# Attention score stage rebuilt: maxima and weights share PSUM tiles in 64-row half blocks, with the stage order rescheduled and the spline taps trimmed

A Trainium2 kernel in Tile, reviewed for correctness before it was run.

## The reference

~~~python
import numpy as np
import jax
import jax.numpy as jnp
def _softmax(x, axis=-1):
    return jax.nn.softmax(x, axis=axis)
def _gelu(x):
    return jax.nn.gelu(x, approximate=True)
def _silu(x):
    return jax.nn.silu(x)
def _sigmoid(x):
    return jax.nn.sigmoid(x)
def _layernorm(x, axis=-1, eps=1e-05):
    m = jnp.mean(x, axis=axis, keepdims=True)
    v = jnp.var(x, axis=axis, keepdims=True)
    return (x - m) / jnp.sqrt(v + eps)
def _scatter_add(tgt, idx, src, axis=0):
    return tgt.at[idx].add(src)
def _segment_sum(src, seg, n):
    return jax.ops.segment_sum(src, seg, n)
kernel_name = 'mk_seq_preln_d1_jaxref_r8_788ef5'
def setup_inputs(seed: int=0):
    np.random.seed(seed)
    _w = jnp.asarray
    def _L0_attn_setup():
        import jax, jax.numpy as jnp
        import numpy as np
        DIM = 256
        N_HEADS = 16
        HEAD_DIM = DIM // N_HEADS
        WINDOW = 32
        B, S = (2, 256)
        key = jax.random.key(seed)
        kx, kq, kk, kv, ko = jax.random.split(key, 5)
        bound = 1.0 / np.sqrt(DIM)
        x = jax.random.normal(kx, (B, S, DIM), dtype=jnp.float32)
        wq = jax.random.uniform(kq, (DIM, DIM), jnp.float32, -bound, bound)
        wk = jax.random.uniform(kk, (DIM, DIM), jnp.float32, -bound, bound)
        wv = jax.random.uniform(kv, (DIM, DIM), jnp.float32, -bound, bound)
        wo = jax.random.uniform(ko, (DIM, DIM), jnp.float32, -bound, bound)
        return {'x': x, 'wq': wq, 'wk': wk, 'wv': wv, 'wo': wo}
    _L0_attn_in = _L0_attn_setup()
    def _L0_ffn_setup():
        import jax, jax.numpy as jnp
        import numpy as np
        HIDDEN = 256
        INTER = 1024
        COMPRESSION = 128.9
        def _n_ctrl(out_size, in_size):
            return max(16, int(out_size * in_size / COMPRESSION))
        def _catmull_rom_grid(n_ctrl, n_samples):
            t = np.linspace(0.0, n_ctrl - 1.0, n_samples, dtype=np.float64)
            i = np.clip(np.floor(t).astype(np.int64), 0, n_ctrl - 2)
            f = (t - i).astype(np.float32)
            idx = np.stack([np.clip(i + k, 0, n_ctrl - 1) for k in (-1, 0, 1, 2)], axis=0)
            return (jnp.asarray(idx.astype(np.int32)), jnp.asarray(f))
        def spline_reconstruct(control_points, out_size, in_size):
            n = out_size * in_size
            idx, f = _catmull_rom_grid(control_points.shape[0], n)
            p0, p1, p2, p3 = (control_points[idx[0]], control_points[idx[1]], control_points[idx[2]], control_points[idx[3]])
            f2 = f * f
            f3 = f2 * f
            w = 0.5 * (2.0 * p1 + (p2 - p0) * f + (2.0 * p0 - 5.0 * p1 + 4.0 * p2 - p3) * f2 + (3.0 * p1 - p0 - 3.0 * p2 + p3) * f3)
            return w.reshape(out_size, in_size)
        key = jax.random.key(seed)
        k0, k1, k2, k3 = jax.random.split(key, 4)
        hidden_states = jax.random.normal(k0, (4, 256, HIDDEN), dtype=jnp.float32)
        gate_cp = jax.random.normal(k1, (_n_ctrl(INTER, HIDDEN),), dtype=jnp.float32) * 0.02
        up_cp = jax.random.normal(k2, (_n_ctrl(INTER, HIDDEN),), dtype=jnp.float32) * 0.02
        down_cp = jax.random.normal(k3, (_n_ctrl(HIDDEN, INTER),), dtype=jnp.float32) * 0.02
        return {'hidden_states': hidden_states, 'gate_cp': gate_cp, 'up_cp': up_cp, 'down_cp': down_cp}
    _L0_ffn_in = _L0_ffn_setup()
    _d = {'L0_attn_x': _L0_attn_in['x'], 'L0_attn_wq': _L0_attn_in['wq'], 'L0_attn_wk': _L0_attn_in['wk'], 'L0_attn_wv': _L0_attn_in['wv'], 'L0_attn_wo': _L0_attn_in['wo'], 'L0_ffn_gate_cp': _L0_ffn_in['gate_cp'], 'L0_ffn_up_cp': _L0_ffn_in['up_cp'], 'L0_ffn_down_cp': _L0_ffn_in['down_cp']}
    _x0 = _d['L0_attn_x']
    _d['L0_attn_x'] = jax.random.normal(jax.random.fold_in(jax.random.key(seed), 1), (16, 256, 256), dtype=_x0.dtype)
    del _x0
    return _d
def reference(L0_attn_x, L0_attn_wq, L0_attn_wk, L0_attn_wv, L0_attn_wo, L0_ffn_gate_cp, L0_ffn_up_cp, L0_ffn_down_cp):
    def _L0_attn_ref(x, wq, wk, wv, wo):
        import jax, jax.numpy as jnp
        import numpy as np
        DIM = 256
        N_HEADS = 16
        HEAD_DIM = DIM // N_HEADS
        WINDOW = 32
        B, S = (2, 256)
        b, s, d = x.shape
        scale = HEAD_DIM ** (-0.5)
        q = (x @ wq.T).reshape(b, s, N_HEADS, HEAD_DIM)
        k = (x @ wk.T).reshape(b, s, N_HEADS, HEAD_DIM)
        v = (x @ wv.T).reshape(b, s, N_HEADS, HEAD_DIM)
        scores = jnp.einsum('bihd,bjhd->bhij', q, k) * scale
        idx = jnp.arange(s)
        mask = idx[None, :] - idx[:, None] > WINDOW // 2
        scores = jnp.where(mask[None, None, :, :], -jnp.inf, scores)
        attn = jax.nn.softmax(scores, axis=-1)
        out = jnp.einsum('bhij,bjhd->bihd', attn, v).reshape(b, s, d)
        return out @ wo.T
    def _L0_ffn_ref(hidden_states, gate_cp, up_cp, down_cp):
        import jax, jax.numpy as jnp
        import numpy as np
        HIDDEN = 256
        INTER = 1024
        COMPRESSION = 128.9
        def _n_ctrl(out_size, in_size):
            return max(16, int(out_size * in_size / COMPRESSION))
        def _catmull_rom_grid(n_ctrl, n_samples):
            t = np.linspace(0.0, n_ctrl - 1.0, n_samples, dtype=np.float64)
            i = np.clip(np.floor(t).astype(np.int64), 0, n_ctrl - 2)
            f = (t - i).astype(np.float32)
            idx = np.stack([np.clip(i + k, 0, n_ctrl - 1) for k in (-1, 0, 1, 2)], axis=0)
            return (jnp.asarray(idx.astype(np.int32)), jnp.asarray(f))
        def spline_reconstruct(control_points, out_size, in_size):
            n = out_size * in_size
            idx, f = _catmull_rom_grid(control_points.shape[0], n)
            p0, p1, p2, p3 = (control_points[idx[0]], control_points[idx[1]], control_points[idx[2]], control_points[idx[3]])
            f2 = f * f
            f3 = f2 * f
            w = 0.5 * (2.0 * p1 + (p2 - p0) * f + (2.0 * p0 - 5.0 * p1 + 4.0 * p2 - p3) * f2 + (3.0 * p1 - p0 - 3.0 * p2 + p3) * f3)
            return w.reshape(out_size, in_size)
        gate_w = spline_reconstruct(gate_cp, INTER, HIDDEN)
        up_w = spline_reconstruct(up_cp, INTER, HIDDEN)
        down_w = spline_reconstruct(down_cp, HIDDEN, INTER)
        gate = jnp.einsum('bsh,ih->bsi', hidden_states, gate_w)
        up = jnp.einsum('bsh,ih->bsi', hidden_states, up_w)
        inter = jax.nn.silu(gate) * up
        return jnp.einsum('bsi,hi->bsh', inter, down_w)
    x = L0_attn_x
    x = x + _L0_attn_ref(_layernorm(x, axis=-1), L0_attn_wq, L0_attn_wk, L0_attn_wv, L0_attn_wo)
    x = x + _L0_ffn_ref(_layernorm(x, axis=-1), L0_ffn_gate_cp, L0_ffn_up_cp, L0_ffn_down_cp)
    return x
_drawn_inputs = setup_inputs
def setup_inputs(seed=0):
    import zlib
    import numpy as np
    out = dict(_drawn_inputs(seed))
    spreads = {}
    factors = {'L0_attn_wq': 4.059, 'L0_attn_wk': 3.93, 'L0_ffn_up_cp': 3.12, 'L0_ffn_down_cp': 3.291}
    for name, (base, spread) in spreads.items():
        noise = np.random.default_rng([zlib.crc32(name.encode()), seed]).standard_normal(out[name].shape)
        drawn = base * np.exp(spread * noise) if base else spread * noise
        out[name] = jnp.asarray(drawn.astype(out[name].dtype))
    for name, factor in factors.items():
        out[name] = (out[name] * factor).astype(out[name].dtype)
    return out
~~~

## The kernel before

This version passed the check below.

~~~python
from contextlib import ExitStack
import numpy as np
import concourse.bass as bass
import concourse.tile as tile
from concourse import mybir
from concourse.masks import make_identity
from concourse._compat import with_exitstack
F32 = mybir.dt.float32
BF16 = mybir.dt.bfloat16
AF = mybir.ActivationFunctionType
ALU = mybir.AluOpType
AX = mybir.AxisListType
PSUM = bass.MemoryType.PSUM
P = 128
B, S, DIM = 16, 256, 256
H, HD = 16, 16
G = 4
LOOK = 16
INTER = 1024
EPS = 1e-5
NEG = -1e30
NROW = 1024
NTAP = 6
N_CTRL = 2033
JB = S + LOOK - P
I1 = 96
W1 = S - I1
M0 = P - LOOK
def spline_basis():
    t = np.linspace(0.0, N_CTRL - 1.0, NROW * 256, dtype=np.float64)
    i = np.clip(np.floor(t).astype(np.int64), 0, N_CTRL - 2)
    f = (t - i).astype(np.float32).astype(np.float64).reshape(NROW, 256)
    r = np.arange(NROW)
    start = 2 * r - r // 64 - 1
    s = i.reshape(NROW, 256) - start[:, None]
    assert s.min() >= 0 and s.max() + 3 < NTAP
    f2, f3 = f * f, f * f * f
    four = (
        0.5 * (-f + 2.0 * f2 - f3),
        0.5 * (2.0 - 5.0 * f2 + 3.0 * f3),
        0.5 * (f + 4.0 * f2 - 3.0 * f3),
        0.5 * (-f2 + f3),
    )
    out = np.zeros((NROW, NTAP, 256), np.float32)
    rr, cc = np.meshgrid(r, np.arange(256), indexing="ij")
    for j, v in enumerate(four):
        out[rr, s + j, cc] = v
    return out
class InOrder:
    def __init__(self, tc, engine):
        self.tc, self.engine = tc, engine
    def __getattr__(self, name):
        fn = getattr(self.engine, name)
        def call(*args, **kwargs):
            return self.tc.keep_in_program_order(fn(*args, **kwargs))
        return call
@with_exitstack
def block_kernel(
    ctx: ExitStack,
    tc: tile.TileContext,
    x: bass.AP,
    wqT: bass.AP,
    wkT: bass.AP,
    wvT: bass.AP,
    woT: bass.AP,
    cps: bass.AP,
    basis: bass.AP,
    out: bass.AP,
):
    nc = tc.nc
    pe, dve, act, pool, sp = (
        InOrder(tc, e) for e in (nc.tensor, nc.vector, nc.scalar, nc.gpsimd, nc.sync)
    )
    const = ctx.enter_context(tc.tile_pool(name="const", bufs=1))
    sb = ctx.enter_context(tc.tile_pool(name="sb", bufs=2))
    sb1 = ctx.enter_context(tc.tile_pool(name="sb1", bufs=1))
    sb3 = ctx.enter_context(tc.tile_pool(name="sb3", bufs=3))
    sb6 = ctx.enter_context(tc.tile_pool(name="sb6", bufs=6))
    sbx = ctx.enter_context(tc.tile_pool(name="sbx", bufs=12))
    dr = ctx.enter_context(tc.tile_pool(name="dr", bufs=2, space=bass.MemoryType.DRAM))
    ps_s = ctx.enter_context(tc.tile_pool(name="ps_s", bufs=2, space=PSUM))
    ps_f = ctx.enter_context(tc.tile_pool(name="ps_f", bufs=2, space=PSUM))
    ps_m = ctx.enter_context(tc.tile_pool(name="ps_m", bufs=2, space=PSUM))
    xs = {}
    def load_x(b, engine):
        xs[b] = sbx.tile([P, 2, DIM], F32, tag="x", name=f"x{b}")
        engine.dma_start(xs[b], x[b].rearrange("(c p) d -> p c d", p=P))
    bases = {}
    def load_basis(tt):
        bases[tt] = sb3.tile([P, NTAP, 256], F32, tag="basis", name=f"basis{tt}")
        act.dma_start(bases[tt], basis[tt * P : (tt + 1) * P])
    load_x(0, sp)
    w_in = {}
    for nm, src in (("q", wqT), ("k", wkT), ("v", wvT), ("o", woT)):
        t = const.tile([P, 2, DIM], F32, tag=f"w{nm}", name=f"w{nm}")
        act.dma_start(t, src.rearrange("(kc p) o -> p kc o", p=P))
        w_in[nm] = t
    cpw = const.tile([P, NROW // P, NTAP * 3], F32, tag="cpw", name="cpw")
    sp.dma_start(cpw, cps)
    load_x(1, sp)
    for tt in range(3):
        load_basis(tt)
    load_x(2, sp)
    ident = const.tile([P, P], F32, tag="ident", name="ident")
    make_identity(nc, ident)
    neghalf = const.tile([P, 2], F32, tag="neghalf", name="neghalf")
    pool.memset(neghalf, -0.5)
    mask0 = const.tile([P, JB], F32, tag="mask0", name="mask0")
    mask1 = const.tile([P, S], F32, tag="mask1", name="mask1")
    masks = (mask0, mask1)
    NQK = 3
    qks = [
        const.tile([P, 2, G, S], F32, tag=f"qk{i}", name=f"qk{i}") for i in range(NQK)
    ]
    vs = [
        const.tile([P, 2, H, 32], F32, tag=f"v{i}", name=f"v{i}") for i in range(NQK)
    ]
    ident2 = const.tile([P, 64], F32, tag="ident2", name="ident2")
    def constants():
        dve.tensor_tensor(ident2, ident[:, 0:64], ident[:, 64:128], ALU.add)
        for t, n, first in ((mask0, JB, 0), (mask1, S, P)):
            pool.memset(t, 0.0)
            pool.affine_select(
                out=t, in_=t, compare_op=ALU.is_ge, fill=NEG, base=first + LOOK,
                pattern=[[-1, n]], channel_multiplier=1,
            )
        for t in qks:
            pool.memset(t[:, 1], -1.0)
        for t in vs:
            pool.memset(t, 0.0)
            pool.memset(t[:, :, :, HD : HD + 1], 1.0)
    gateT = const.tile([P, 2, INTER], F32, tag="gateT", name="gateT")
    upT = const.tile([P, 2, INTER], F32, tag="upT", name="upT")
    downT = const.tile([P, 8, DIM], F32, tag="downT", name="downT")
    xns, xnTs, mxs, aus, aos, recs, x2s, x2Ts = ({} for _ in range(8))
    es, inters, pgs = {}, {}, {}
    def layernorm(b, nm):
        src = xs[b]
        stats = sb.tile([P, 2, 6], F32, tag="stats", name=f"stats{nm}{b}")
        mv = sb.tile([P, 2, 2], F32, tag="mv", name=f"mv{nm}{b}")
        for c in range(2):
            dve.bn_stats(stats[:, c, :], src[:, c, :])
            dve.bn_aggr(mv[:, c, :], stats[:, c, :])
        rstd = sb.tile([P, 2], F32, tag="rstd", name=f"rstd{nm}{b}")
        dve.tensor_scalar_add(rstd, mv[:, :, 1], EPS)
        pool.tensor_tensor(rstd, rstd, neghalf, ALU.pow)
        xn = sb.tile([P, 2, DIM], F32, tag="xn", name=f"xn{nm}{b}")
        for c in range(2):
            dve.tensor_scalar(
                xn[:, c, :], src[:, c, :], mv[:, c, 0:1], rstd[:, c : c + 1],
                ALU.subtract, ALU.mult,
            )
        return xn
    def transposed(src, dst, nm):
        pt = ps_m.tile([P, 2, S], F32, tag="m", name=f"p{nm}")
        for kc in range(2):
            for c in range(2):
                pe.transpose(
                    pt[:, kc, c * P : (c + 1) * P],
                    src[:, c, kc * P : (kc + 1) * P],
                    ident,
                )
        act.copy(dst, pt)
    def norm_a(b):
        xns[b] = layernorm(b, "a")
    def turn_a(b):
        xnTs[b] = sb.tile([P, 2, S], F32, tag="xnT", name=f"xnT{b}")
        transposed(xns.pop(b), xnTs[b], f"ta{b}")
    def project_qk(b):
        qkc = sb.tile([P, 2, 2, S], F32, tag="qkc", name=f"qkc{b}")
        for i, nm in enumerate("qk"):
            pq = ps_m.tile([P, 2, S], F32, tag="m", name=f"p{nm}{b}")
            for oc in range(2):
                for kc in range(2):
                    pe.matmul(
                        pq[:, oc, :],
                        lhsT=w_in[nm][:, kc, oc * P : (oc + 1) * P],
                        rhs=xnTs[b][:, kc, :],
                        start=(kc == 0),
                        stop=(kc == 1),
                    )
            act.activation(
                qkc[:, i], pq, AF.Copy, scale=HD**-0.5 if nm == "q" else 1.0
            )
        for gg in range(2):
            for r in range(4):
                at = 64 * gg + 16 * r
                sp.dma_start(
                    qks[b % NQK][32 * r : 32 * r + HD, :, gg::2, :], qkc[at : at + HD]
                )
    def project_v(b):
        pv = ps_m.tile([P, 2, DIM], F32, tag="m", name=f"pv{b}")
        for c in range(2):
            for kc in range(2):
                pe.matmul(
                    pv[:, c, :],
                    lhsT=xnTs[b][:, kc, c * P : (c + 1) * P],
                    rhs=w_in["v"][:, kc, :],
                    start=(kc == 0),
                    stop=(kc == 1),
                )
        for c in range(2):
            act.copy(
                vs[b % NQK][:, c, :, 0:HD],
                pv[:, c, :].rearrange("p (h d) -> p h d", d=HD),
            )
        del xnTs[b]
    def maxima(b, g):
        qk = qks[b % NQK]
        if g == 0:
            mxs[b] = sb.tile([P, 2, H], F32, tag="mx", name=f"mx{b}")
        tiles = [
            ps_s.tile([P, 2, 512], F32, tag="s", name=f"n{b}_{g}_{pr}") for pr in range(2)
        ]
        for c, j, n in ((0, 0, JB), (1, JB, S)):
            for r in range(4):
                q4 = slice(32 * r, 32 * r + HD)
                pe.matmul(
                    tiles[r // 2][:, r % 2, j : j + n],
                    lhsT=qk[q4, 0, g, c * P : (c + 1) * P],
                    rhs=qk[q4, 1, g, 0:n],
                    start=(c == 0),
                    stop=(c == 1),
                )
        for r in range(4):
            h = 4 * g + r
            for c, j, n in ((0, 0, JB), (1, JB, S)):
                seen = sb.tile([P, S], BF16, tag="seen", name=f"z{b}_{h}_{c}")
                dve.tensor_tensor_reduce(
                    out=seen[:, 0:n],
                    in0=tiles[r // 2][:, r % 2, j : j + n],
                    in1=masks[c],
                    scale=1.0,
                    scalar=NEG,
                    op0=ALU.add,
                    op1=ALU.max,
                    accum_out=mxs[b][:, c, h : h + 1],
                )
    def turn_max(b):
        mx = mxs.pop(b)
        pm = ps_m.tile([H, S], F32, tag="m", name=f"pm{b}")
        for c in range(2):
            pe.transpose(pm[:, c * P : (c + 1) * P], mx[:, c, :], ident)
        mxT = sb.tile([H, S], F32, tag="mxT", name=f"mxT{b}")
        act.copy(mxT, pm)
        for g in range(G):
            sp.dma_start(qks[b % NQK][HD:P:32, 0, g, :], mxT[4 * g : 4 * g + 4, :])
    def weigh(b, g):
        qk = qks[b % NQK]
        tiles = [
            ps_s.tile([P, 2, 512], F32, tag="s", name=f"t{b}_{g}_{pr}") for pr in range(2)
        ]
        for c, i, n in ((0, 0, S), (1, I1, W1)):
            for r in range(4):
                q4 = slice(32 * r, 32 * r + HD + 1)
                pe.matmul(
                    tiles[r // 2][:, r % 2, c * S : c * S + n],
                    lhsT=qk[q4, 1, g, c * P : (c + 1) * P],
                    rhs=qk[q4, 0, g, i : i + n],
                    start=(c == 0),
                    stop=(c == 1),
                )
        for pr in range(2):
            e = sb6.tile([P, 2, S + W1], F32, tag="es", name=f"e{b}_{g}_{pr}")
            act.activation(e, tiles[pr][:, :, 0 : S + W1], AF.Exp)
            for at, n, first in ((0, M0, 0), (S, P + LOOK, I1 - P)):
                pool.affine_select(
                    out=e[:, :, at : at + n], in_=e[:, :, at : at + n],
                    compare_op=ALU.is_ge, fill=0.0, base=first + LOOK,
                    pattern=[[0, 2], [1, n]], channel_multiplier=-1,
                )
            es[b, g, pr] = e
    def values(b, g2):
        if g2 == 0:
            aus[b] = sb.tile([P, G, S], F32, tag="au", name=f"au{b}")
        po = ps_m.tile([P, 2, S], F32, tag="m", name=f"po{b}_{g2}")
        for gg in range(2):
            g = 2 * g2 + gg
            for c, i, n in ((0, 0, S), (1, I1, W1)):
                for r in range(4):
                    pe.matmul(
                        po[32 * r : 32 * r + 32, gg, i : i + n],
                        lhsT=vs[b % NQK][:, c, 4 * g + r, :],
                        rhs=es[b, g, r // 2][:, r % 2, c * S : c * S + n],
                        start=(c == 0),
                        stop=(c == 1),
                    )
        act.copy(aus[b][:, 2 * g2 : 2 * g2 + 2, :], po)
    def gather(b):
        au = aus.pop(b)
        den = sb.tile([4 * H, 64], F32, tag="den", name=f"den{b}")
        for g in range(G):
            sp.dma_start(
                den[16 * g : 16 * g + 16, :],
                au[HD:P:32, g, :].rearrange("r (q c) -> r q c", q=4),
            )
        recs[b] = den
        aos[b] = sb.tile([P, 2, S], F32, tag="ac", name=f"ac{b}")
        for gg in range(2):
            for r in range(4):
                at = 64 * gg + 16 * r
                sp.dma_start(aos[b][at : at + HD], au[32 * r : 32 * r + HD, gg::2, :])
    def invert(b):
        den = recs.pop(b)
        rec = sb.tile([4 * H, 64], F32, tag="rec", name=f"rec{b}")
        dve.reciprocal(rec, den)
        rd = dr.tile([H, S], F32, tag="rd", name=f"rd{b}")
        sp.dma_start(rd.rearrange("h (q c) -> (h q) c", q=4), rec)
        rb = sb.tile([P, 2, S], F32, tag="rb", name=f"rb{b}")
        for oc in range(2):
            sp.dma_start(
                rb[:, oc, :],
                rd[8 * oc : 8 * oc + 8, :].unsqueeze(1).to_broadcast([8, HD, S]),
            )
        recs[b] = rb
    def divide(b):
        dve.tensor_tensor(aos[b], aos[b], recs.pop(b), ALU.mult)
    def project_o(b):
        py = ps_m.tile([P, 2, DIM], F32, tag="m", name=f"py{b}")
        ao = aos.pop(b)
        for c in range(2):
            for kc in range(2):
                pe.matmul(
                    py[:, c, :],
                    lhsT=ao[:, kc, c * P : (c + 1) * P],
                    rhs=w_in["o"][:, kc, :],
                    start=(kc == 0),
                    stop=(kc == 1),
                )
        dve.tensor_tensor(xs[b], xs[b], py, ALU.add)
        x2s[b] = layernorm(b, "f")
    def turn_f(b):
        x2Ts[b] = sb3.tile([P, 2, S], F32, tag="x2T", name=f"x2T{b}")
        transposed(x2s.pop(b), x2Ts[b], f"tf{b}")
    def gate_up(b, i):
        if i == 0:
            inters[b] = sb.tile([P, 8, S], F32, tag="inter", name=f"inter{b}")
        pp = []
        for nm, w in (("g", gateT), ("u", upT)):
            t = ps_f.tile([P, 2, S], F32, tag="f", name=f"p{nm}{b}_{i}")
            for ic in range(2):
                for kc in range(2):
                    at = (2 * i + ic) * P
                    pe.matmul(
                        t[:, ic, :],
                        lhsT=w[:, kc, at : at + P],
                        rhs=x2Ts[b][:, kc, :],
                        start=(kc == 0),
                        stop=(kc == 1),
                    )
            pp.append(t)
        th = sb.tile([P, 2, S], F32, tag="th", name=f"th{b}_{i}")
        act.activation(th, pp[0], AF.Tanh, scale=0.5)
        dve.scalar_tensor_tensor(th, th, 1.0, pp[0], ALU.add, ALU.mult)
        dve.tensor_tensor(inters[b][:, 2 * i : 2 * i + 2, :], th, pp[1], ALU.mult)
    def down(b, c):
        inter = inters[b]
        pd = ps_f.tile([P, DIM], F32, tag="f", name=f"pd{b}_{c}")
        for ic in range(8):
            pe.matmul(
                pd,
                lhsT=inter[:, ic, c * P : (c + 1) * P],
                rhs=downT[:, ic, :],
                start=(ic == 0),
                stop=(ic == 7),
            )
        dve.tensor_tensor(xs[b][:, c, :], xs[b][:, c, :], pd, ALU.add)
        if c == 1:
            sp.dma_start(out[b].rearrange("(c p) d -> p c d", p=P), xs.pop(b))
    diags = {}
    def diagonal(tt):
        diags[tt] = sb.tile([P, 3 * NTAP, 64], F32, tag="diag", name=f"diag{tt}")
        dve.tensor_tensor(
            diags[tt],
            ident2.unsqueeze(1).to_broadcast([P, 3 * NTAP, 64]),
            cpw[:, tt].unsqueeze(2).to_broadcast([P, 3 * NTAP, 64]),
            ALU.mult,
        )
    def spline(tt):
        bt, diag = bases.pop(tt), diags.pop(tt)
        pw = [
            ps_f.tile([P, 2, S], F32, tag="f", name=f"pw{tt}_{half}") for half in range(2)
        ]
        for kc in range(2):
            for k in range(NTAP):
                for half in range(2):
                    rows = slice(64 * half, 64 * half + 64)
                    pe.matmul(
                        pw[half][:, kc, 0:192],
                        lhsT=bt[rows, k, kc * P : (kc + 1) * P],
                        rhs=diag[rows, 3 * k : 3 * k + 3, :],
                        start=(k == 0),
                        stop=(k == NTAP - 1),
                    )
        for half in range(2):
            at = tt * P + 64 * half
            act.copy(gateT[:, :, at : at + 64], pw[half][:, :, 0:64])
            act.copy(upT[:, :, at : at + 64], pw[half][:, :, 64:128])
            for kc in range(2):
                act.activation(
                    downT[:, kc::2, at // 4 : at // 4 + 16],
                    pw[half][:, kc, 128:192].rearrange("p (o q) -> p q o", q=4),
                    AF.Copy,
                    scale=0.5,
                )
        if tt + 3 < NROW // P:
            load_basis(tt + 3)
        if tt + 2 < NROW // P:
            diagonal(tt + 2)
    weights = iter(range(NROW // P))
    def fill(s, i):
        if s < 3:
            tt = next(weights, None) if s > 0 else None
            if tt is not None:
                spline(tt)
        else:
            b = s - 4 if i > 0 else s - 5
            do(gate_up, b, (i - 1) % 4)
    def do(stage, b, *args):
        if 0 <= b < B:
            stage(b, *args)
    norm_a(0)
    constants()
    turn_a(0)
    diagonal(0)
    diagonal(1)
    for s in range(B + 6):
        pb, nb, tb, ob, db = s, s - 1, s - 2, s - 3, s - 5
        if 3 <= s + 2 < B:
            load_x(s + 2, sp)
        do(maxima, nb, 0)
        do(values, ob, 1)
        do(gather, ob)
        fill(s, 0)
        do(weigh, tb, 0)
        do(turn_f, ob - 1)
        do(project_qk, pb)
        do(maxima, nb, 1)
        do(invert, ob)
        fill(s, 1)
        do(norm_a, pb + 1)
        do(weigh, tb, 1)
        do(down, db, 0)
        do(maxima, nb, 2)
        fill(s, 2)
        do(divide, ob)
        do(weigh, tb, 2)
        do(values, tb, 0)
        do(turn_a, pb + 1)
        do(down, db, 1)
        do(maxima, nb, 3)
        fill(s, 3)
        do(weigh, tb, 3)
        do(project_o, ob)
        do(project_v, pb)
        do(turn_max, nb)
def kernel(**inputs):
    import concourse.bacc as bacc
    from concourse.bass_utils import run_bass_kernel_spmd
    def cp(name):
        a = np.asarray(inputs[name])
        return np.concatenate([a[:1], a[:1], a, a[-1:], a[-1:]])
    arrays = {"x": np.ascontiguousarray(inputs["L0_attn_x"])}
    for nm in ("wq", "wk", "wv", "wo"):
        arrays[nm + "T"] = np.ascontiguousarray(np.asarray(inputs["L0_attn_" + nm]).T)
    r = np.arange(NROW)
    at = (2 * r - r // 64)[:, None] + np.arange(NTAP)
    taps = np.stack([cp(f"L0_ffn_{nm}_cp")[at] for nm in ("gate", "up", "down")], axis=2)
    arrays["cps"] = np.ascontiguousarray(
        taps.reshape(NROW // P, P, NTAP * 3).transpose(1, 0, 2)
    )
    arrays["basis"] = spline_basis()
    nc = bacc.Bacc("TRN2", target_bir_lowering=False, num_devices=1)
    args = [
        nc.dram_tensor(n, a.shape, mybir.dt.from_np(a.dtype), kind="ExternalInput").ap()
        for n, a in arrays.items()
    ]
    out = nc.dram_tensor("out", (B, S, DIM), F32, kind="ExternalOutput").ap()
    with tile.TileContext(nc) as tc:
        block_kernel(tc, *args, out)
    r = run_bass_kernel_spmd(nc, [arrays], core_ids=[0])
    return r.results[0]["out"]
~~~

## The change

The change computes only the score blocks that the look-ahead mask can leave alive, in 64-row halves. It packs the row maxima of one batch and the exponent scores of the previous batch into the same PSUM banks through `inner` and `outer`. Corners that are not computed lie wholly in the masked region, so the additive mask or `affine_select` discards them. A zero memset of both score slots at the start keeps those corners finite. The spline drops the tap that is always zero in each half, and the stages are reordered so that the engines overlap better.

~~~diff
--- before.py
+++ after.py
@@ -22,11 +22,13 @@
 NROW = 1024
 NTAP = 6
 N_CTRL = 2033
 JB = S + LOOK - P
-I1 = 96
+HB = P // 2
+I1 = P - LOOK
 W1 = S - I1
 M0 = P - LOOK
+W0 = JB + HB + LOOK
 def spline_basis():
     t = np.linspace(0.0, N_CTRL - 1.0, NROW * 256, dtype=np.float64)
     i = np.clip(np.floor(t).astype(np.int64), 0, N_CTRL - 2)
     f = (t - i).astype(np.float32).astype(np.float64).reshape(NROW, 256)
@@ -44,8 +46,9 @@
     out = np.zeros((NROW, NTAP, 256), np.float32)
     rr, cc = np.meshgrid(r, np.arange(256), indexing="ij")
     for j, v in enumerate(four):
         out[rr, s + j, cc] = v
+    assert not out[:, NTAP - 1, :P].any() and not out[:, 0, P:].any()
     return out
 class InOrder:
     def __init__(self, tc, engine):
         self.tc, self.engine = tc, engine
@@ -74,8 +77,9 @@
     const = ctx.enter_context(tc.tile_pool(name="const", bufs=1))
     sb = ctx.enter_context(tc.tile_pool(name="sb", bufs=2))
     sb1 = ctx.enter_context(tc.tile_pool(name="sb1", bufs=1))
     sb3 = ctx.enter_context(tc.tile_pool(name="sb3", bufs=3))
+    sb4 = ctx.enter_context(tc.tile_pool(name="sb4", bufs=4))
     sb6 = ctx.enter_context(tc.tile_pool(name="sb6", bufs=6))
     sbx = ctx.enter_context(tc.tile_pool(name="sbx", bufs=12))
     dr = ctx.enter_context(tc.tile_pool(name="dr", bufs=2, space=bass.MemoryType.DRAM))
     ps_s = ctx.enter_context(tc.tile_pool(name="ps_s", bufs=2, space=PSUM))
@@ -204,39 +208,93 @@
                 vs[b % NQK][:, c, :, 0:HD],
                 pv[:, c, :].rearrange("p (h d) -> p h d", d=HD),
             )
         del xnTs[b]
-    def maxima(b, g):
-        qk = qks[b % NQK]
-        if g == 0:
-            mxs[b] = sb.tile([P, 2, H], F32, tag="mx", name=f"mx{b}")
-        tiles = [
-            ps_s.tile([P, 2, 512], F32, tag="s", name=f"n{b}_{g}_{pr}") for pr in range(2)
-        ]
-        for c, j, n in ((0, 0, JB), (1, JB, S)):
-            for r in range(4):
-                q4 = slice(32 * r, 32 * r + HD)
-                pe.matmul(
-                    tiles[r // 2][:, r % 2, j : j + n],
-                    lhsT=qk[q4, 0, g, c * P : (c + 1) * P],
-                    rhs=qk[q4, 1, g, 0:n],
-                    start=(c == 0),
-                    stop=(c == 1),
-                )
+    def score_tiles(nm):
+        return [ps_s.tile([P, 2, 512], F32, tag="s", name=f"{nm}_{pr}") for pr in range(2)]
+    def scores(tiles, qk, maxima, g, first, to, n):
+        half = slice(first % P, first % P + HB)
+        for r in range(4):
+            q4 = slice(32 * r, 32 * r + HD + (0 if maxima else 1))
+            on = 0 if maxima else 1
+            pe.matmul(
+                tiles[r // 2][half, r % 2, to : to + n],
+                lhsT=qk[q4, on, g, first : first + HB],
+                rhs=qk[q4, 1 - on, g, 0:n] if maxima else qk[q4, 0, g, S - n : S],
+                start=True,
+                stop=True,
+            )
+    def find_max(tiles, b, g, c, at, n):
         for r in range(4):
             h = 4 * g + r
-            for c, j, n in ((0, 0, JB), (1, JB, S)):
-                seen = sb.tile([P, S], BF16, tag="seen", name=f"z{b}_{h}_{c}")
-                dve.tensor_tensor_reduce(
-                    out=seen[:, 0:n],
-                    in0=tiles[r // 2][:, r % 2, j : j + n],
-                    in1=masks[c],
-                    scale=1.0,
-                    scalar=NEG,
-                    op0=ALU.add,
-                    op1=ALU.max,
-                    accum_out=mxs[b][:, c, h : h + 1],
-                )
+            seen = sb.tile([P, S], BF16, tag="seen", name=f"z{b}_{h}_{c}")
+            dve.tensor_tensor_reduce(
+                out=seen[:, 0:n],
+                in0=tiles[r // 2][:, r % 2, at : at + n],
+                in1=masks[c],
+                scale=1.0,
+                scalar=NEG,
+                op0=ALU.add,
+                op1=ALU.max,
+                accum_out=mxs[b][:, c, h : h + 1],
+            )
+    def inner(nb, tb, g):
+        tiles = score_tiles(f"x{nb}_{g}")
+        has_n, has_t = 0 <= nb < B, 0 <= tb < B
+        qn, qt = qks[nb % NQK], qks[tb % NQK]
+        if has_n:
+            if g == 0:
+                mxs[nb] = sb.tile([P, 2, H], F32, tag="mx", name=f"mx{nb}")
+            scores(tiles, qn, True, g, P, S, P + HB + LOOK)
+        if has_t:
+            scores(tiles, qt, False, g, HB, HB - LOOK, S - HB + LOOK)
+        if has_n:
+            scores(tiles, qn, True, g, P + HB, S, S)
+        if has_t:
+            scores(tiles, qt, False, g, 0, 0, S)
+        if has_n:
+            find_max(tiles, nb, g, 1, S, S)
+        if has_t:
+            for pr in range(2):
+                e = sb6.tile([P, 2, S], F32, tag="e0", name=f"e0{tb}_{g}_{pr}")
+                act.activation(e, tiles[pr][:, :, 0:S], AF.Exp)
+                pool.affine_select(
+                    out=e[:, :, 0:M0], in_=e[:, :, 0:M0],
+                    compare_op=ALU.is_ge, fill=0.0, base=LOOK,
+                    pattern=[[0, 2], [1, M0]], channel_multiplier=-1,
+                )
+                es[tb, 0, g, pr] = e
+    def outer(nb, tb, g2):
+        tiles = score_tiles(f"y{nb}_{g2}")
+        has_n, has_t = 0 <= nb < B, 0 <= tb < B
+        qn, qt = qks[nb % NQK], qks[tb % NQK]
+        for gi in range(2):
+            g, at = 2 * g2 + gi, W0 * gi
+            if has_n:
+                scores(tiles, qn, True, g, 0, at, HB + LOOK)
+                scores(tiles, qn, True, g, HB, at, P + LOOK)
+            if has_t:
+                scores(tiles, qt, False, g, P, at + HB + LOOK, W1)
+                scores(tiles, qt, False, g, P + HB, at + JB, W1 - HB)
+        if has_n:
+            for gi in range(2):
+                find_max(tiles, nb, 2 * g2 + gi, 0, W0 * gi, JB)
+        if has_t:
+            for pr in range(2):
+                e = sb4.tile([P, 2, 2, W1], F32, tag="e1", name=f"e1{tb}_{g2}_{pr}")
+                act.activation(
+                    e,
+                    tiles[pr][:, :, 0 : 2 * W0].rearrange("p r (g c) -> p r g c", g=2)[
+                        :, :, :, W0 - W1 : W0
+                    ],
+                    AF.Exp,
+                )
+                pool.affine_select(
+                    out=e[:, :, :, 0:P], in_=e[:, :, :, 0:P],
+                    compare_op=ALU.is_ge, fill=0.0, base=I1 + LOOK - P,
+                    pattern=[[0, 2], [0, 2], [1, P]], channel_multiplier=-1,
+                )
+                es[tb, 1, g2, pr] = e
     def turn_max(b):
         mx = mxs.pop(b)
         pm = ps_m.tile([H, S], F32, tag="m", name=f"pm{b}")
         for c in range(2):
@@ -244,33 +302,8 @@
         mxT = sb.tile([H, S], F32, tag="mxT", name=f"mxT{b}")
         act.copy(mxT, pm)
         for g in range(G):
             sp.dma_start(qks[b % NQK][HD:P:32, 0, g, :], mxT[4 * g : 4 * g + 4, :])
-    def weigh(b, g):
-        qk = qks[b % NQK]
-        tiles = [
-            ps_s.tile([P, 2, 512], F32, tag="s", name=f"t{b}_{g}_{pr}") for pr in range(2)
-        ]
-        for c, i, n in ((0, 0, S), (1, I1, W1)):
-            for r in range(4):
-                q4 = slice(32 * r, 32 * r + HD + 1)
-                pe.matmul(
-                    tiles[r // 2][:, r % 2, c * S : c * S + n],
-                    lhsT=qk[q4, 1, g, c * P : (c + 1) * P],
-                    rhs=qk[q4, 0, g, i : i + n],
-                    start=(c == 0),
-                    stop=(c == 1),
-                )
-        for pr in range(2):
-            e = sb6.tile([P, 2, S + W1], F32, tag="es", name=f"e{b}_{g}_{pr}")
-            act.activation(e, tiles[pr][:, :, 0 : S + W1], AF.Exp)
-            for at, n, first in ((0, M0, 0), (S, P + LOOK, I1 - P)):
-                pool.affine_select(
-                    out=e[:, :, at : at + n], in_=e[:, :, at : at + n],
-                    compare_op=ALU.is_ge, fill=0.0, base=first + LOOK,
-                    pattern=[[0, 2], [1, n]], channel_multiplier=-1,
-                )
-            es[b, g, pr] = e
     def values(b, g2):
         if g2 == 0:
             aus[b] = sb.tile([P, G, S], F32, tag="au", name=f"au{b}")
         po = ps_m.tile([P, 2, S], F32, tag="m", name=f"po{b}_{g2}")
@@ -280,9 +313,11 @@
                 for r in range(4):
                     pe.matmul(
                         po[32 * r : 32 * r + 32, gg, i : i + n],
                         lhsT=vs[b % NQK][:, c, 4 * g + r, :],
-                        rhs=es[b, g, r // 2][:, r % 2, c * S : c * S + n],
+                        rhs=es[b, 1, g2, r // 2][:, r % 2, gg, :]
+                        if c
+                        else es[b, 0, g, r // 2][:, r % 2, :],
                         start=(c == 0),
                         stop=(c == 1),
                     )
         act.copy(aus[b][:, 2 * g2 : 2 * g2 + 2, :], po)
@@ -327,8 +362,9 @@
                     start=(kc == 0),
                     stop=(kc == 1),
                 )
         dve.tensor_tensor(xs[b], xs[b], py, ALU.add)
+    def norm_f(b):
         x2s[b] = layernorm(b, "f")
     def turn_f(b):
         x2Ts[b] = sb3.tile([P, 2, S], F32, tag="x2T", name=f"x2T{b}")
         transposed(x2s.pop(b), x2Ts[b], f"tf{b}")
@@ -381,17 +417,17 @@
         pw = [
             ps_f.tile([P, 2, S], F32, tag="f", name=f"pw{tt}_{half}") for half in range(2)
         ]
         for kc in range(2):
-            for k in range(NTAP):
+            for k in range(kc, kc + NTAP - 1):
                 for half in range(2):
                     rows = slice(64 * half, 64 * half + 64)
                     pe.matmul(
                         pw[half][:, kc, 0:192],
                         lhsT=bt[rows, k, kc * P : (kc + 1) * P],
                         rhs=diag[rows, 3 * k : 3 * k + 3, :],
-                        start=(k == 0),
-                        stop=(k == NTAP - 1),
+                        start=(k == kc),
+                        stop=(k == kc + NTAP - 2),
                     )
         for half in range(2):
             at = tt * P + 64 * half
             act.copy(gateT[:, :, at : at + 64], pw[half][:, :, 0:64])
@@ -407,19 +443,20 @@
             load_basis(tt + 3)
         if tt + 2 < NROW // P:
             diagonal(tt + 2)
     weights = iter(range(NROW // P))
+    def do(stage, b, *args):
+        if 0 <= b < B:
+            stage(b, *args)
     def fill(s, i):
         if s < 3:
             tt = next(weights, None) if s > 0 else None
             if tt is not None:
                 spline(tt)
         else:
-            b = s - 4 if i > 0 else s - 5
-            do(gate_up, b, (i - 1) % 4)
-    def do(stage, b, *args):
-        if 0 <= b < B:
-            stage(b, *args)
+            do(gate_up, s - 4 if i < 3 else s - 5, i)
+    for t in score_tiles("zero"):
+        dve.memset(t, 0.0)
     norm_a(0)
     constants()
     turn_a(0)
     diagonal(0)
@@ -427,34 +464,33 @@
     for s in range(B + 6):
         pb, nb, tb, ob, db = s, s - 1, s - 2, s - 3, s - 5
         if 3 <= s + 2 < B:
             load_x(s + 2, sp)
-        do(maxima, nb, 0)
+        inner(nb, tb, 0)
         do(values, ob, 1)
         do(gather, ob)
-        fill(s, 0)
-        do(weigh, tb, 0)
+        fill(s, 3)
+        inner(nb, tb, 1)
+        do(invert, ob)
         do(turn_f, ob - 1)
         do(project_qk, pb)
-        do(maxima, nb, 1)
-        do(invert, ob)
-        fill(s, 1)
+        outer(nb, tb, 0)
+        fill(s, 0)
         do(norm_a, pb + 1)
-        do(weigh, tb, 1)
-        do(down, db, 0)
-        do(maxima, nb, 2)
-        fill(s, 2)
-        do(divide, ob)
-        do(weigh, tb, 2)
+        inner(nb, tb, 2)
         do(values, tb, 0)
         do(turn_a, pb + 1)
+        fill(s, 1)
+        do(divide, ob)
+        inner(nb, tb, 3)
+        do(down, db, 0)
+        outer(nb, tb, 1)
+        do(project_o, ob)
+        fill(s, 2)
+        do(norm_f, ob)
+        do(turn_max, nb)
+        do(project_v, pb)
         do(down, db, 1)
-        do(maxima, nb, 3)
-        fill(s, 3)
-        do(weigh, tb, 3)
-        do(project_o, ob)
-        do(project_v, pb)
-        do(turn_max, nb)
 def kernel(**inputs):
     import concourse.bacc as bacc
     from concourse.bass_utils import run_bass_kernel_spmd
     def cp(name):
~~~

## The check

The check is the build for the chip, then a run in the instruction-level simulator with its race detector on. The run must end, and the outputs must be finite and agree with the reference within bounds. The ways it can end:

A. it passes
B. a data race: two accesses to the same memory (SBUF, PSUM or DRAM) that nothing orders, a PSUM bank conflict among them
C. a semaphore race: a wait that different increments can meet, or an increment or clear that is not ordered with a wait and can change what the wait sees
D. deadlock or hang: instructions wait on each other for ever, whether the build finds the cycle, the simulator stops, or the run times out
E. NaN or inf turns up in an output or on the way
F. wrong values: finite, but they differ from the reference by more than the check allows
G. a read of memory that was never written or still holds another tile's data, or an access out of bounds
H. the build refuses the kernel: no space, an operand or instruction that the hardware rules do not allow, or a check of the builder such as low-precision accumulation
I. the chip stops the program with an error

## The review, before the run

**Score tiles (tag `s`, two slots of two banks).** PE writes them, DVE reads them in `find_max`, and ACT reads them for `AF.Exp`. Each head `r` has its own bank through `tiles[r // 2][..., r % 2]`, so different row groups never write one bank together.

Coverage in `inner`:
- `scores(tiles, qn, True, g, P, S, P + HB + LOOK)` writes partitions 0–63, columns 256–463.
- `scores(tiles, qn, True, g, P + HB, S, S)` writes partitions 64–127, columns 256–511.
- `scores(tiles, qt, False, g, HB, HB - LOOK, ...)` writes partitions 64–127, columns 48–255.
- The last call writes partitions 0–63, columns 0–255.

The readers take more than that. `find_max(tiles, nb, g, 1, S, S)` reads columns 256–511 on all 128 partitions. Partitions 0–63, columns 464–511 have no writer in this tile. `act.activation(e, tiles[pr][:, :, 0:S], AF.Exp)` reads partitions 64–127, columns 0–47, which also have no writer.

The only cover is `for t in score_tiles("zero"): dve.memset(t, 0.0)`. That writes two other tiles, which are released before the `x...` and `y...` tiles take their slots. It removes the NaN fill, but the bytes still belong to the zero tiles, and later to an older score tile. The simulator refuses such a read.

The first case comes at s = 1. `inner(0, -1, 0)` has only the `nb` side, and its first `find_max` reads the 64 × 48 corner. `outer` at s = 1 would repeat it: without `tb`, partitions 0–63, columns 80–143 of each `W0` strip are unwritten. In steady state `outer` is fully covered, but `inner` never is. This place deserves the least trust.

**Numerics of the corners.** These are harmless as arithmetic. `mask1` keeps j ≤ 144 + p, so at p ≤ 63 every column from 208 is at -1e30. In `e0`, 16 + i − p is at most −1 for i ≤ 47 and p ≥ 64, so zero is filled. In `e1`, the base is 0 and i' < 64 ≤ p, so zero is filled. Raw scores have a standard deviation near 5.3, so exp stays finite. Wrong values or inf are therefore unlikely.

**Written bits.** Every score matmul has `start=True, stop=True`. The Trainium skill's PSUM page says a first matmul clears bits, not data, so neighbouring columns survive. It also means the untouched corners keep old contents rather than zeros.

**DVE and ACT on one bank.** `find_max` and `AF.Exp` now read the same bank from two engines, which the version before never did without a data dependence. The framework is described as serialising any same-bank pair within a tensor. Some doubt remains about read against read.

**Exponent buffers.** `e0` has 6 slots. Four are live from groups 2 and 3, and `inner(…, 0)` makes six. `values(ob, 1)` then frees four, and groups 1 and 2 bring it back to six before `values(tb, 0)`. `e1` peaks at two of four. The keys `es[b, 1, g2, r // 2]` match their writers.

**Other rings.**
- `mx` gets all of c = 1 from four `inner` calls and all of c = 0 from two `outer` calls before `turn_max`.
- `xnT` and `inter` peak at two live tiles.
- `qks` and `vs` are reused only after batch s − 3 has finished reading.
- All four `gate_up` parts precede `down`.

**Empty tiles.** At s = 0 and s ≥ 18, `score_tiles` makes tiles that nothing writes. A slot is taken at the first write, so these should be inert.

**Space.** SBUF comes to about 210,200 bytes per partition before padding, against roughly 212,992 usable. PSUM uses exactly 8 banks.

**Spline.** In the first half the tap offset stays ≤ 1 (largest relative position 0.992). In the second half it stays ≥ 1 (smallest 0.008). The new assertion holds, and start and stop match the five taps.

Chances: A 15%, B 7%, C 1%, D 3%, E 2%, F 2%, G 65%, H 4%, I 1%.

Forecast: G.

## The result

The version read memory that it had not written, or went out of bounds.

~~~text
RuntimeError: Attempt to read data for psum tensor x0_0_0_234 (id: 8) accessed memory that's potentially conflicting with
  - zero_0_128 (line 213, id: 1)
~~~

## The repair

A later version passed the same check. Against the failing version:

~~~diff
--- before.py
+++ after.py
@@ -82,7 +82,7 @@
     sb6 = ctx.enter_context(tc.tile_pool(name="sb6", bufs=6))
     sbx = ctx.enter_context(tc.tile_pool(name="sbx", bufs=12))
     dr = ctx.enter_context(tc.tile_pool(name="dr", bufs=2, space=bass.MemoryType.DRAM))
-    ps_s = ctx.enter_context(tc.tile_pool(name="ps_s", bufs=2, space=PSUM))
+    ps_s = ctx.enter_context(tc.tile_pool(name="ps_s", bufs=1, space=PSUM))
     ps_f = ctx.enter_context(tc.tile_pool(name="ps_f", bufs=2, space=PSUM))
     ps_m = ctx.enter_context(tc.tile_pool(name="ps_m", bufs=2, space=PSUM))
     xs = {}
@@ -209,9 +209,10 @@
                 pv[:, c, :].rearrange("p (h d) -> p h d", d=HD),
             )
         del xnTs[b]
-    def score_tiles(nm):
-        return [ps_s.tile([P, 2, 512], F32, tag="s", name=f"{nm}_{pr}") for pr in range(2)]
-    def scores(tiles, qk, maxima, g, first, to, n):
+    tiles = [
+        ps_s.tile([P, 2, 512], F32, tag=f"s{pr}", name=f"scores{pr}") for pr in range(2)
+    ]
+    def scores(qk, maxima, g, first, to, n):
         half = slice(first % P, first % P + HB)
         for r in range(4):
             q4 = slice(32 * r, 32 * r + HD + (0 if maxima else 1))
@@ -223,7 +224,7 @@
                 start=True,
                 stop=True,
             )
-    def find_max(tiles, b, g, c, at, n):
+    def find_max(b, g, c, at, n):
         for r in range(4):
             h = 4 * g + r
             seen = sb.tile([P, S], BF16, tag="seen", name=f"z{b}_{h}_{c}")
@@ -238,21 +239,20 @@
                 accum_out=mxs[b][:, c, h : h + 1],
             )
     def inner(nb, tb, g):
-        tiles = score_tiles(f"x{nb}_{g}")
         has_n, has_t = 0 <= nb < B, 0 <= tb < B
         qn, qt = qks[nb % NQK], qks[tb % NQK]
         if has_n:
             if g == 0:
                 mxs[nb] = sb.tile([P, 2, H], F32, tag="mx", name=f"mx{nb}")
-            scores(tiles, qn, True, g, P, S, P + HB + LOOK)
+            scores(qn, True, g, P, S, P + HB + LOOK)
         if has_t:
-            scores(tiles, qt, False, g, HB, HB - LOOK, S - HB + LOOK)
+            scores(qt, False, g, HB, HB - LOOK, S - HB + LOOK)
         if has_n:
-            scores(tiles, qn, True, g, P + HB, S, S)
+            scores(qn, True, g, P + HB, S, S)
         if has_t:
-            scores(tiles, qt, False, g, 0, 0, S)
+            scores(qt, False, g, 0, 0, S)
         if has_n:
-            find_max(tiles, nb, g, 1, S, S)
+            find_max(nb, g, 1, S, S)
         if has_t:
             for pr in range(2):
                 e = sb6.tile([P, 2, S], F32, tag="e0", name=f"e0{tb}_{g}_{pr}")
@@ -264,20 +264,19 @@
                 )
                 es[tb, 0, g, pr] = e
     def outer(nb, tb, g2):
-        tiles = score_tiles(f"y{nb}_{g2}")
         has_n, has_t = 0 <= nb < B, 0 <= tb < B
         qn, qt = qks[nb % NQK], qks[tb % NQK]
         for gi in range(2):
             g, at = 2 * g2 + gi, W0 * gi
             if has_n:
-                scores(tiles, qn, True, g, 0, at, HB + LOOK)
-                scores(tiles, qn, True, g, HB, at, P + LOOK)
+                scores(qn, True, g, 0, at, HB + LOOK)
+                scores(qn, True, g, HB, at, P + LOOK)
             if has_t:
-                scores(tiles, qt, False, g, P, at + HB + LOOK, W1)
-                scores(tiles, qt, False, g, P + HB, at + JB, W1 - HB)
+                scores(qt, False, g, P, at + HB + LOOK, W1)
+                scores(qt, False, g, P + HB, at + JB, W1 - HB)
         if has_n:
             for gi in range(2):
-                find_max(tiles, nb, 2 * g2 + gi, 0, W0 * gi, JB)
+                find_max(nb, 2 * g2 + gi, 0, W0 * gi, JB)
         if has_t:
             for pr in range(2):
                 e = sb4.tile([P, 2, 2, W1], F32, tag="e1", name=f"e1{tb}_{g2}_{pr}")
@@ -454,7 +453,7 @@
                 spline(tt)
         else:
             do(gate_up, s - 4 if i < 3 else s - 5, i)
-    for t in score_tiles("zero"):
+    for t in tiles:
         dve.memset(t, 0.0)
     norm_a(0)
     constants()
~~~

## Which parts matter

Each of these was run through the same check:

- only the part of the repair at lines 85 to 85 (from `ps_s = ctx.enter_context(tc.tile_pool(name="ps_s", bufs=2, space=PSUM)`) of the failing version: deadlocked ("DeadlockException: Deadlock detected! / Tile x0_0_1_235 (needed by I-239, InstMatmult from kernel.py::58) is waiting for a slot of tag 's' of pool 'ps_s' (bufs=1); all of that tag's slots are held by x0_0_0_234. / If the tiles on a line above must be live at the same time, raise bufs= for their tag or give some of them another tag.")
- the repair without its part at lines 85 to 85 (from `ps_s = ctx.enter_context(tc.tile_pool(name="ps_s", bufs=2, space=PSUM)`) of the failing version: was refused by the build ("ValueError: Not enough space for pool "ps_f" with 4 kb per partition, max_allocated=0 in MemoryType.PSUM. There was 0 banks left /   Pool allocated at kernel.py:86 /   line 515, in kernel: block_kernel(tc, *args, out)")

## Why

**The fault.** `score_tiles` makes two new tiles of tag `s` on every call, and the change no longer writes all that it reads from them. `find_max(tiles, nb, g, 1, S, S)` reads columns 256–511 on all 128 partitions. With P = 128, HB = 64, LOOK = 16 and S = 256, the maxima have two writers there:

- `scores(tiles, qn, True, g, P, S, P + HB + LOOK)` writes partitions 0–63, columns 256–463.
- `scores(tiles, qn, True, g, P + HB, S, S)` writes partitions 64–127, columns 256–511.

Partitions 0–63, columns 464–511 therefore have no writer in that tile. The version before had no such hole: `maxima` wrote columns 0–399 on all partitions, and `weigh` wrote all it passed to `AF.Exp`.

The intended cover was `for t in score_tiles("zero"):` with `dve.memset(t, 0.0)`. That memset writes the tiles `zero_0` and `zero_1`, not the tiles read later.

**The message.** At s = 0 both `nb` and `tb` are negative, so `inner` and `outer` make tiles that nothing writes and that take no slot. At s = 1, `inner(0, -1, 0)` makes `x0_0_0` and `x0_0_1`. Their first matmuls take the two slots, and `x0_0_0` gets the one `zero_0` had. The only reader of `x0_0_0` in that trip is `find_max`, because `has_t` is false. Its read meets bytes last written through `zero_0`, and the tool names that pair.

**The repair.** Two tiles, tags `s0` and `s1`, are made once, and `scores`, `find_max`, `inner` and `outer` all use them. `for t in tiles:` now zeroes the tiles that are read, so each corner has a writer in its own tile. Dropping the `tiles` arguments and the `score_tiles` calls is how this is spelled.

The change to `bufs=1` makes room and is no cure alone. Two tags with two slots of two banks take all eight banks, and the run without that line was refused with "There was 0 banks left". With one slot per tag the tiles take four banks, as before.

The run with only that line deadlocked. In code order `x0_0_0` is written first (r = 0, 1), then `x0_0_1` (r = 2, 3). The later tile waits for the single slot of `s`. The earlier one holds it, because its second `scores` call and its `find_max` come after that wait.

**Cure or silence.** Ownership is cured, and the values did not matter as long as they were finite and small beside 1e30 and, in the corner that `AF.Exp` reads, exp of them stayed finite. Partitions 0–63, columns 464–511 are written by no matmul of `inner` or `outer`, so they stay zero, and `mask1` holds -1e30 there. Partitions 64–127, columns 0–47, which `AF.Exp` reads, hold older scores from `outer`. `affine_select` fills them with 0.0, since 16 + 47 − 64 = −1.

**Not settled.** The message gives no addresses and does not name the reading instruction. Whether the `AF.Exp` corner, or `outer` at the first and last trips, would also have been refused is not run. Shared tiles without the memset are also not run.

## On a chip

Probably only the checker objects. The new tile takes the same bytes after the old one is released, and the Trainium skill's PSUM page says a first matmul clears status bits and not data, so the corners would hold zeros or older finite scores, which `mask0`, `mask1` and `affine_select` then discard. This is reasoning from that page and the code; nothing shown ran on a chip.

## The review in hindsight

The review was right and named both the place and the trip. The deciding step was to set written rectangles against read rectangles, partitions included, and then to ask whose bytes the memset covers: "That writes two other tiles, which are released before the `x...` and `y...` tiles take their slots." Its "The first case comes at s = 1" agrees with the names `x0_0_0` and `zero_0` in the message. Its remark that empty tiles take no slot fits too, since `zero_0` is still the previous owner.

One sentence is right about the matmul, which zeroes nothing, but can be misread: "the untouched corners keep old contents rather than zeros." The `outer` strips end at column 447 (2 × 224 − 1), and `inner` writes partitions 0–63 only up to column 463. The old contents of that corner would therefore be the memset's zeros; of the two corners of `inner`, the one at partitions 64–127, columns 0–47 picks up older scores. The forecast does not depend on this.

The doubt about DVE and ACT reading one bank is closed as far as this check goes, since the repaired version keeps both reads and passed; no chip run is shown.

## What to carry to other kernels

When a change computes only part of a block but still reads the whole, list the written and the read rectangles per tile, partitions as well as columns, and include the first and last trips where one producer is absent. A memset through one tile does not initialise a later tile in the same slot: the simulator goes by tile, not by address. If leftover bytes are meant to persist, check what each reader does with them, keep one tile for the whole kernel, give each tile that is live at once its own slot (by tag or by `bufs`), and count the banks again: here two tags at `bufs=2` left none, and one tag at `bufs=1` deadlocked.
